# A change to a kernel

A Trainium2 kernel in raw Bass. Each change is traced through the code before it is run; then its result is given, and at the end why.

## The inputs

From the reference program:

~~~python
kernel_name = 'mk_sandwich_d1_jaxref_r4_087db0'
_drawn_inputs = setup_inputs
def setup_inputs(seed: int=0):
    np.random.seed(seed)
    _w = jnp.asarray
    def _L0_attn_setup():
        import jax, jax.numpy as jnp
        import numpy as np
        N_EMBED = 512
        N_HEAD = 16
        HEAD_DIM = N_EMBED // N_HEAD
        def _rotate(x):
            x1, x2 = jnp.split(x, 2, axis=-1)
            return jnp.concatenate((-x2, x1), axis=-1)
        key = jax.random.key(seed)
        k1, k2, k3 = jax.random.split(key, 3)
        B, T = (2, 512)
        x = jax.random.normal(k1, (B, T, N_EMBED), dtype=jnp.float32)
        w_attn = jax.random.normal(k2, ((N_HEAD + 2) * HEAD_DIM, N_EMBED), dtype=jnp.float32) * 0.02
        w_out = jax.random.normal(k3, (N_EMBED, N_EMBED), dtype=jnp.float32) * 0.02
        return {'x': x, 'w_attn': w_attn, 'w_out': w_out}
    _L0_attn_in = _L0_attn_setup()
    def _L0_ffn_setup():
        import jax, jax.numpy as jnp
        import numpy as np
        key = jax.random.key(seed)
        k1, k2, k3, k4 = jax.random.split(key, 4)
        B, S, D_IN, D_OUT = (4, 1024, 512, 512)
        x = jax.random.normal(k1, (B, S, D_IN), dtype=jnp.float32)
        weight = jax.random.normal(k2, (D_OUT, D_IN), dtype=jnp.float32) * 0.02
        scale_weight = jax.random.uniform(k3, (D_OUT,), dtype=jnp.float32, minval=0.5, maxval=1.5)
        bias = jax.random.normal(k4, (D_OUT,), dtype=jnp.float32) * 0.02
        return {'x': x, 'weight': weight, 'scale_weight': scale_weight, 'bias': bias}
    _L0_ffn_in = _L0_ffn_setup()
    _d = {'L0_attn_x': _L0_attn_in['x'], 'L0_attn_w_attn': _L0_attn_in['w_attn'], 'L0_attn_w_out': _L0_attn_in['w_out'], 'L0_ffn_weight': _L0_ffn_in['weight'], 'L0_ffn_scale_weight': _L0_ffn_in['scale_weight'], 'L0_ffn_bias': _L0_ffn_in['bias']}
    _x0 = _d['L0_attn_x']
    _d['L0_attn_x'] = jax.random.normal(jax.random.fold_in(jax.random.key(seed), 1), (1, 2048, 512), dtype=_x0.dtype)
    del _x0
    return _d
def setup_inputs(seed=0):
    import zlib
    import numpy as np
    out = dict(_drawn_inputs(seed))
    spreads = {}
    factors = {}
    for name, (base, spread) in spreads.items():
        noise = np.random.default_rng([zlib.crc32(name.encode()), seed]).standard_normal(out[name].shape)
        drawn = base * np.exp(spread * noise) if base else spread * noise
        out[name] = jnp.asarray(drawn.astype(out[name].dtype))
    for name, factor in factors.items():
        out[name] = (out[name] * factor).astype(out[name].dtype)
    return out
~~~

## The kernel

This version passes the check below. Parts that the changes do not touch are left out, as marked.

~~~python
from contextlib import ExitStack
import concourse.bass as bass
from concourse import mybir
F32 = mybir.dt.float32
F32R = mybir.dt.float32r
ALU = mybir.AluOpType
ACT = mybir.ActivationFunctionType
AX = mybir.AxisListType
P = 128
T = 2048
E = 512
D = 32
H = E // D
QKV = E + 2 * D
KE = E // P
TILES = T // P
QB = 512
NQB = T // QB
UT = QB // P
HG = P // D
NG = NQB * H // HG
KC = T // P
KB = T // QB
QROWS = 3 * D
MROW = QROWS
AROWS = QROWS + 2
SCALE = float(D) ** -0.5
EPS = 1e-5
PV_LAG = 4
PRING = 8
MAXUNITS = HG * UT * KB
MAX_PLAN = [0, 2, 6, 6, 3, 3, 6, 6, 6, 6, 6, 6, 6, 2, 0, 0]
assert sum(MAX_PLAN) == MAXUNITS and len(MAX_PLAN) == KC
TAKE_STEP = PV_LAG
FILLS = 3 * HG
def build(nc, x, w_qkv_t, w_out_t, w_ffn_t, ffn_scale, ffn_bias, cos, sin, eye, out):
    x_t = x.rearrange("b (t p) e -> p (b t) e", p=P)
    out_t = out.rearrange("b (t p) e -> p (b t) e", p=P)
    with ExitStack() as ctx:
        def sb(name, shape, dt=F32):
            return ctx.enter_context(nc.sbuf_tensor(name, shape, dt))
        def psum(name, shape):
            return ctx.enter_context(nc.psum_tensor(name, shape, F32))
        def sem(name):
            return ctx.enter_context(nc.semaphore(name))
        wout = sb("wout", [P, KE, E])
        wffn = sb("wffn", [P, KE, E])
        bias_b = sb("bias_b", [P, E])
# ... lines 49 to 57 left out
        k_op = sb("k_op", [AROWS, T], F32R)
        q_op = sb("q_op", [AROWS, 2, HG, QB], F32R)
        v_sb = sb("v_sb", [P, KC, D])
        probs = sb("probs", [P, PRING, HG * QB])
        pair_sum = sb("pair_sum", [P, 2, HG * QB])
        wqkv = pair_sum[:].rearrange("p b n -> p (b n)")[:, 0:KE * QKV].rearrange("p (k n) -> p k n", k=KE)
        max_part = sb("max_part", [P, HG * UT, KB])
        neg_max = sb("neg_max", [P, HG * UT])
        nm_hi = sb("nm_hi", [HG * UT, P], F32R)
        nm_lo = sb("nm_lo", [HG * UT, P], F32R)
        o_sb = sb("o_sb", [P, QB])
        den_sb = sb("den_sb", [P, QB])
        rden = sb("rden", [P, QB])
        def room(slot, n, size=E):
            return probs[:, slot, 0:n * size].rearrange("p (n e) -> p n e", n=n)
        x_in = [room(0, 4), room(1, 4)]
        xln = room(2, 4)
        xT = room(3, 2)
        q_rot = probs[:, 3, 2 * E:4 * E].rearrange("p (n e) -> p n e", n=2)
        rot_a = room(4, 1, E + D)[:, 0, :]
# ... lines 78 to 81 left out
        yn = probs[:, 2, 0:2 * E].rearrange("p (n e) -> p n e", n=2)
        xl2 = probs[:, 2, 2 * E:4 * E].rearrange("p (n e) -> p n e", n=2)
        x2T = probs[:, 3, 0:2 * E].rearrange("p (n e) -> p n e", n=2)
        zb = probs[:, 3, 2 * E:4 * E].rearrange("p (n e) -> p n e", n=2)
        att_t = room(4, 4)
        zn = probs[:, 5, 0:2 * E].rearrange("p (n e) -> p n e", n=2)
        o_t = probs[:, 5, 2 * E:4 * E].rearrange("p (n e) -> p n e", n=2)
        st_a = sb("st_a", [P, 4, 6])
        mv_a = sb("mv_a", [P, 4, 2])
        sd_a = sb("sd_a", [P, 4])
        rs_a = sb("rs_a", [P, 4])
        st_e = sb("st_e", [P, 3, 6])
        mv_e = sb("mv_e", [P, 3, 2, 2])
        sd_e = sb("sd_e", [P, 3, 2])
        rs_e = sb("rs_e", [P, 3, 2])
        nm_e = sb("nm_e", [P, 2])
        s_ps = psum("s_ps", [P, 2, 2 * QB])
        mx_ps = psum("mx_ps", [P, 2, QB])
        o_ps = psum("o_ps", [P, QB])
        den_ps = psum("den_ps", [P, QB])
        w_loaded = sem("w_loaded")
        t_loaded = sem("t_loaded")
        e_loaded = sem("e_loaded")
        x_loaded = [sem("x_loaded0"), sem("x_loaded1")]
# ... lines 106 to 108 left out
        stats_a = sem("stats_a")
        std_a = sem("std_a")
        normed = sem("normed")
        x_turned = sem("x_turned")
        xT_ready = sem("xT_ready")
        qkv_done = sem("qkv_done")
        v_taken = sem("v_taken")
# ... lines 116 to 120 left out
        mx_done = sem("mx_done")
        mx_reduced = sem("mx_reduced")
# ... lines 123 to 126 left out
        qk_done = sem("qk_done")
        exp_done = sem("exp_done")
# ... lines 129 to 132 left out
        den_taken = sem("den_taken")
# ... lines 134 to 138 left out
        y_stat = sem("y_stat")
# ... lines 140 to 148 left out
        x2_turned = sem("x2_turned")
        x2T_ready = sem("x2T_ready")
        z_done = sem("z_done")
        z_biased = sem("z_biased")
# ... lines 153 to 157 left out
        stored = [sem("stored0"), sem("stored1")]
        def wait(eng, s, n):
            if not isinstance(n, int) or n > 0:
                eng.wait_ge(s, n)
        def span(eng, first, last, end, body):
            for i in range(first):
                body(i)
            with eng.Fori(first, end - last) as i:
                body(i)
            for i in range(end - last, end):
                body(i)
        PAIRS = NG // 2
        SLOT_CHUNKS = NQB + 1
        def has(tile):
            return not isinstance(tile, int) or 0 <= tile < TILES
        block = ctx.enter_context(nc.Block())
        @block.sync
        def _(sp):
# ... lines 176 to 190 left out
            def fill(g, b):
                for h in range(HG):
                    rows = slice(h * D, (h + 1) * D)
                    for at, part in enumerate((q_hi, q_hi, q_lo)):
                        sp.dma_start(q_op[at * D:(at + 1) * D, b, h, :].bitcast(F32),
                                     part[rows, bass.ds(g, 1), :]).then_inc(q_filled[b], 16)
            def fill_max(g, b):
                wait(sp, neg_split, 2 * (g + 1))
                for at, part in enumerate((nm_hi, nm_lo)):
                    sp.dma_start(q_op[MROW + at:MROW + at + 1, b, :, :].rearrange("r h (u q) -> r (h u) q", u=UT)
                                 .bitcast(F32), part[:].bitcast(F32)).then_inc(m_filled, 16)
# ... lines 202 to 205 left out
            def turn(j):
                for b in range(2):
                    g = 2 * j + b
                    if isinstance(g, int) and g + 1 == NG:
                        break
                    wait(sp, qk_done, 2 * KC * g)
                    fill(g + 1, 1 - b)
                    fill_max(g + 1, 1 - b)
            span(sp, 1, 1, PAIRS, turn)
            sp.wait_ge(att_ready, NG)
            sp.wait_ge(pv_done, NG * KC)
            sp.wait_ge(pairs_summed, NG * KC // 2)
            def slots(j):
                for u in range(4):
# ... lines 220 to 233 left out
        def _(pool):
            nc.gpsimd.memset(ones[:], 1.0).then_inc(const_set, 1)
            nc.gpsimd.memset(eps[:], EPS).then_inc(const_set, 1)
            pool.wait_ge(const_set, 2)
            nc.gpsimd.memset(k_op[MROW:MROW + 2, :].bitcast(F32), 1.0).then_inc(const_set, 1)
            pool.wait_ge(e_loaded, 64)
            pool.wait_ge(const_set, 3)
            for k in range(KE):
                nc.gpsimd.tensor_tensor(wffn[:, k, :], wffn[:, k, :], scale_b[:], ALU.mult).then_inc(scaled, 1)
            def turn(j):
                for i in range(KC):
                    n = j * KC + i
                    wait(pool, exp_done, 4 * n + 4)
                    wait(pool, den_done, n - 1)
                    c = 2 * i % PRING
                    nc.gpsimd.tensor_tensor(pair_sum[:, i % 2, :], probs[:, c, :], probs[:, c + 1, :],
                                            ALU.add).then_inc(pairs_summed, 1)
            span(pool, 1, 1, PAIRS, turn)
            def slots(j):
                for u in range(4):
                    s = 4 * j + u
                    if has(s - 1):
                        t, r = s - 1, (u - 1) % 4
                        pool.wait_ge(y_normed, t + 1)
                        pool.wait_ge(xe_loaded[r], 16 * ((j if r < 3 else j - 1) + 1))
                        wait(pool, xl2_ready, t - 3)
                        wait(pool, o_ready, t - 3)
                        nc.gpsimd.tensor_tensor(x1[:, r, :], xe_in[:, r, :], yn[:, (u - 1) % 2, :],
                                                ALU.add).then_inc(x1_ready, 1)
                    if has(s - 4):
                        pool.wait_ge(zn_ready, s - 3)
                        wait(pool, stored[u % 2], 16 * (2 * j - 2 + u // 2))
                        nc.gpsimd.tensor_tensor(o_t[:, u % 2, :], x1[:, u, :], zn[:, u % 2, :],
                                                ALU.add).then_inc(o_ready, 1)
            span(pool, 1, 1, SLOT_CHUNKS, slots)
        @block.scalar
        def _(act):
            act.wait_ge(const_set, 3)
            def chunk(j):
                act.wait_ge(stats_a, j + 1)
                nc.scalar.activation(sd_a[:], mv_a[:, :, 1], ACT.Sqrt, bias=eps[:, 0:1]).then_inc(std_a, 1)
                def take_xT(u):
                    t = 4 * j + u
                    act.wait_ge(x_turned, t + 1)
                    wait(act, qkv_done, t - 1)
                    nc.scalar.activation(xT[:, u % 2, :], mx_ps[:, u % 2, :], ACT.Copy).then_inc(xT_ready, 1)
                def take_v(u):
                    t = 4 * j + u
                    act.wait_ge(qkv_done, t + 1)
                    nc.scalar.activation(v_sb[:, bass.ds(t, 1), :],
                                         s_ps[:, u % 2, E + D:QKV].unsqueeze(1), ACT.Copy).then_inc(v_taken, 1)
                def take_hi(u):
                    t = 4 * j + u
                    act.wait_ge(q_turned, t + 1)
                    nc.scalar.activation(q_hi[:, bass.ds(4 * j, 4), u * P:(u + 1) * P].bitcast(F32R),
                                         o_ps[:].rearrange("p (q n) -> p q n", q=KE), ACT.Copy).then_inc(hi_taken, 1)
                    nc.scalar.activation(k_op[0:QROWS, bass.ds(t * P, P)],
                                         den_ps[0:QROWS, 0:P], ACT.Copy).then_inc(hi_taken, 1)
                take_xT(0)
                take_xT(1)
                take_v(0)
                take_xT(2)
                take_v(1)
                take_hi(0)
                take_xT(3)
                take_v(2)
                take_hi(1)
                take_v(3)
                take_hi(2)
                take_hi(3)
            span(act, 1, 0, NQB, chunk)
            act.wait_ge(lo_taken, 2 * TILES)
            act.wait_ge(q_turned, TILES)
            def turn(j):
                for i in range(2 * KC):
                    b, c = divmod(i, KC)
                    if c == TAKE_STEP and not (isinstance(j, int) and j == 0 and b == 0):
                        act.wait_ge(den_done, (2 * j + b) * KC // 2)
                        wait(act, den_inv, 2 * j + b - 1)
                        nc.scalar.activation(den_sb[:], den_ps[:], ACT.Copy).then_inc(den_taken, 1)
                    n = j * 2 * KC + i
                    for p in range(2):
                        act.wait_ge(qk_done, 2 * n + p + 1)
                        if p == 0:
                            wait(act, pv_done, n - PRING + 1)
                            wait(act, pairs_summed, j * KC + (i // 2 - PRING // 2 + 1))
                        nc.scalar.activation(probs[:, i % PRING, p * 2 * QB:(p + 1) * 2 * QB], s_ps[:, p, :],
                                             ACT.Exp, scale=SCALE).then_inc(exp_done, 1)
            span(act, 1, 1, PAIRS, turn)
            act.wait_ge(den_done, NG * KC // 2)
            act.wait_ge(den_inv, NG - 1)
            nc.scalar.activation(den_sb[:], den_ps[:], ACT.Copy).then_inc(den_taken, 1)
            def std(stat, done, k, t, r):
                act.wait_ge(stat, t + 1)
                nc.scalar.activation(sd_e[:, k, r:r + 1], mv_e[:, k, r, 1:2], ACT.Sqrt,
                                     bias=eps[:, 0:1]).then_inc(done, 1)
            def slots(j):
                for u in range(4):
                    s = 4 * j + u
                    if has(s - 1):
                        std(y_stat, y_std, 0, s - 1, (u - 1) % 2)
                    if has(s - 2):
                        std(x1_stat, x1_std, 1, s - 2, u % 2)
                    if has(s - 3):
                        act.wait_ge(x2_turned, s - 2)
                        wait(act, z_done, s - 4)
                        nc.scalar.activation(x2T[:, (u - 3) % 2, :], mx_ps[:, (u - 3) % 2, :],
                                             ACT.Copy).then_inc(x2T_ready, 1)
                    if has(s - 4):
                        std(z_stat, z_std, 2, s - 4, u % 2)
                    if has(s - 1):
                        act.wait_ge(y_coef, s)
                        wait(act, x1_ready, s - 2)
                        nc.scalar.activation(yn[:, (u - 1) % 2, :], s_ps[:, (u - 1) % 2, 0:E], ACT.Identity,
                                             bias=nm_e[:, (u - 1) % 2:(u - 1) % 2 + 1],
                                             scale=rs_e[:, 0, (u - 1) % 2:(u - 1) % 2 + 1]).then_inc(y_normed, 1)
            span(act, 1, 1, SLOT_CHUNKS, slots)
        @block.vector
        def _(dve):
            dve.wait_ge(t_loaded, 48)
            CHUNK_STEPS = 3 + 1 + 4 * 4
            def chunk_pair(i):
                for b in range(2):
                    j = 2 * i + b
                    own = [CHUNK_STEPS * j]
                    def step(ins):
                        own[0] = own[0] + 1
                        ins.then_inc(dve_step, 1)
                    def settle():
                        dve.wait_ge(dve_step, own[0])
                    dve.wait_ge(x_loaded[b], 16 * (i + 1))
                    for u in range(4):
                        nc.vector.bn_stats(st_a[:, u, :], x_in[b][:, u, :])
                    nc.vector.drain()
                    for u in range(4):
                        ins = nc.vector.bn_aggr(mv_a[:, u, :], st_a[:, u, :])
                        if u < 3:
                            step(ins)
                        else:
                            ins.then_inc(stats_a, 1)
                    dve.wait_ge(std_a, j + 1)
                    step(nc.vector.reciprocal(rs_a[:], sd_a[:]))
                    settle()
                    for u in range(4):
                        wait(dve, x_turned, 4 * j + u - 3)
                        nc.vector.tensor_scalar(xln[:, u, :], x_in[b][:, u, :], mv_a[:, u, 0:1], rs_a[:, u:u + 1],
                                                ALU.subtract, ALU.mult).then_inc(normed, 1)
                    def rotate(u):
                        t = 4 * j + u
                        n = H + 1
                        src = s_ps[:, u % 2, 0:E + D].rearrange("p (h two d) -> p h two d", two=2, d=D // 2)
                        ra = rot_a.rearrange("p (h d) -> p h d", d=D)
                        rb = rot_b.rearrange("p (h two d) -> p h two d", two=2, d=D // 2)
                        cs = cos_sb[:, bass.ds(t, 1), :].to_broadcast([P, n, D])
                        sn = sin_sb[:, bass.ds(t, 1), :]
                        dve.wait_ge(qkv_done, t + 1)
                        dve.wait_ge(v_taken, t + 1)
                        settle()
                        step(nc.vector.tensor_tensor(
                            ra, s_ps[:, u % 2, 0:E + D].rearrange("p (h d) -> p h d", d=D), cs, ALU.mult))
                        for half in range(2):
                            step(nc.vector.tensor_tensor(
                                rb[:, :, half, :], src[:, :, 1 - half, :],
                                sn[:, :, half * D // 2:(half + 1) * D // 2].to_broadcast([P, n, D // 2]), ALU.mult))
                        settle()
                        wait(dve, q_turned, t - 1)
                        step(nc.vector.tensor_tensor(q_rot[:, u % 2, :], rot_a[:, 0:E], rot_b[:, 0:E], ALU.add))
                        nc.vector.tensor_tensor(k3[:, u % 2, :].rearrange("p (n d) -> p n d", n=3),
                                                rot_a[:, E:E + D].unsqueeze(1).to_broadcast([P, 3, D]),
                                                rot_b[:, E:E + D].unsqueeze(1).to_broadcast([P, 3, D]),
                                                ALU.add).then_inc(rotated, 1)
                        settle()
                        dve.wait_ge(rotated, t + 1)
                    def take_lo(u):
                        t = 4 * j + u
                        dve.wait_ge(hi_taken, 2 * t + 2)
                        at = (slice(None), bass.ds(4 * j, 4), slice(u * P, (u + 1) * P))
                        nc.vector.tensor_tensor(q_lo[at].bitcast(F32R), o_ps[:].rearrange("p (q n) -> p q n", q=KE),
                                                q_hi[at], ALU.subtract).then_inc(lo_taken, 1)
                        kl = k_op[D:2 * D, bass.ds(t * P, P)]
                        nc.vector.tensor_tensor(kl, den_ps[D:2 * D, 0:P], kl.bitcast(F32),
                                                ALU.subtract).then_inc(lo_taken, 1)
                    rotate(0)
                    rotate(1)
                    rotate(2)
                    take_lo(0)
                    rotate(3)
                    take_lo(1)
                    take_lo(2)
                    take_lo(3)
            span(dve, 1, 0, NQB // 2, chunk_pair)
            def reduce_units(g, first, count):
                for k in range(first, first + count):
                    n = g * MAXUNITS + k
                    dve.wait_ge(mx_done, n + 1)
                    nc.vector.tensor_reduce(max_part[:, k // KB, k % KB:k % KB + 1], mx_ps[:, k % 2, :], AX.X,
                                            ALU.max).then_inc(mx_reduced, 1)
            def negate(g):
                dve.wait_ge(mx_reduced, (g + 1) * MAXUNITS)
                wait(dve, neg_turned, g)
                nc.vector.tensor_reduce(neg_max[:], max_part[:], AX.X, ALU.max, negate=True).then_inc(neg_ready, 1)
            def split(g):
                dve.wait_ge(neg_turned, g + 1)
# ... lines 437 to 457 left out
            def turn(j):
                for b in range(2):
                    g = 2 * j + b
                    more = not (isinstance(g, int) and g + 1 == NG)
                    before = not (isinstance(g, int) and g == 0)
                    first = 0
                    for c in range(KC):
                        if c == TAKE_STEP and before:
                            take(g - 1)
                        if more:
                            reduce_units(g + 1, first, MAX_PLAN[c])
                            first += MAX_PLAN[c]
                            if MAX_PLAN[c] and first == MAXUNITS:
                                negate(g + 1)
                                split(g + 1)
                        if c == TAKE_STEP and before:
                            invert(g - 1)
                        if c == TAKE_STEP + 1 and before:
                            finish(g - 1)
# ... lines 477 to 480 left out
            def stats(src, k, r, stat, t):
                nc.vector.bn_stats(st_e[:, k, :], src)
                nc.vector.drain()
                nc.vector.bn_aggr(mv_e[:, k, r, :], st_e[:, k, :]).then_inc(stat, 1)
# ... lines 485 to 487 left out
            def slots(j):
                for u in range(4):
                    s = 4 * j + u
                    if has(s - 1):
                        t, r = s - 1, (u - 1) % 2
                        dve.wait_ge(y_done, t + 1)
                        wait(dve, y_normed, t - 1)
                        stats(s_ps[:, r, 0:E], 0, r, y_stat, t)
                    if has(s - 2):
                        t, r = s - 2, u % 2
                        dve.wait_ge(x1_ready, t + 1)
                        wait(dve, xl2_ready, t - 1)
                        stats(x1[:, (u - 2) % 4, :], 1, r, x1_stat, t)
                    if has(s - 4):
                        t, r = s - 4, u % 2
                        dve.wait_ge(z_done, t + 1)
                        wait(dve, zn_ready, t)
                        nc.vector.tensor_tensor(zb[:, r, :], s_ps[:, r, E:2 * E], bias_b[:], ALU.add).then_inc(z_biased, 1)
                        dve.wait_ge(z_biased, t + 1)
                        stats(zb[:, r, :], 2, r, z_stat, t)
                    if has(s - 1):
                        t, r = s - 1, (u - 1) % 2
                        dve.wait_ge(y_std, t + 1)
                        nc.vector.reciprocal(rs_e[:, 0, r:r + 1], sd_e[:, 0, r:r + 1]).then_inc(y_inv, 1)
                        dve.wait_ge(y_inv, t + 1)
                        nc.vector.tensor_scalar(nm_e[:, r:r + 1], mv_e[:, 0, r, 0:1], rs_e[:, 0, r:r + 1], -1.0,
# ... lines 514 to 530 left out
        def _(pe):
            def turn_tile(dst, src):
                for k in range(KE):
                    last = nc.tensor.transpose(dst[:, k * P:(k + 1) * P], src[:, k * P:(k + 1) * P], ident[:])
                return last
            pe.wait_ge(t_loaded, 48)
            pe.wait_ge(w_loaded, 16)
            def chunk(j):
                def turn_x(u):
                    t = 4 * j + u
                    pe.wait_ge(normed, t + 1)
                    wait(pe, xT_ready, t - 1)
                    turn_tile(mx_ps[:, u % 2, :], xln[:, u, :]).then_inc(x_turned, 1)
                def project(u):
                    t = 4 * j + u
                    pe.wait_ge(xT_ready, t + 1)
                    wait(pe, rotated, t - 1)
                    wait(pe, v_taken, t - 1)
                    for cols in (slice(0, E), slice(E, QKV)):
                        for k in range(KE):
                            last = nc.tensor.matmul(s_ps[:, u % 2, cols], xT[:, u % 2, k * P:(k + 1) * P],
                                                    wqkv[:, k, cols], start=(k == 0), stop=(k == KE - 1))
                    last.then_inc(qkv_done, 1)
                def turn_qk(u):
                    t = 4 * j + u
                    pe.wait_ge(rotated, t + 1)
                    wait(pe, lo_taken, 2 * t)
                    turn_tile(o_ps[:], q_rot[:, u % 2, :])
                    nc.tensor.transpose(den_ps[0:QROWS, 0:P], k3[:, u % 2, :], ident[:]).then_inc(q_turned, 1)
                turn_x(0)
                turn_x(1)
                project(0)
                turn_x(2)
                project(1)
                turn_qk(0)
                turn_x(3)
                project(2)
                turn_qk(1)
                project(3)
                turn_qk(2)
                turn_qk(3)
            span(pe, 1, 0, NQB, chunk)
            def max_units(g, b, first, count):
                for k in range(first, first + count):
                    h, u, kb = k // (UT * KB), k // KB % UT, k % KB
                    n = g * MAXUNITS + k
                    wait(pe, mx_reduced, n - 1)
                    nc.tensor.matmul(mx_ps[:, k % 2, :], q_op[0:QROWS, b, h, u * P:(u + 1) * P],
                                     k_op[0:QROWS, kb * QB:(kb + 1) * QB], start=True, stop=True).then_inc(mx_done, 1)
            def turn_max(g):
                pe.wait_ge(neg_ready, g + 1)
                nc.tensor.transpose(mx_ps[0:HG * UT, 0, 0:P], neg_max[:], ident[:]).then_inc(neg_turned, 1)
            def scores(n, b, c, p):
                wait(pe, exp_done, 2 * n + p - 1)
                for h in (2 * p, 2 * p + 1):
                    last = nc.tensor.matmul(s_ps[:, p, (h % 2) * QB:(h % 2 + 1) * QB], k_op[:, c * P:(c + 1) * P],
                                            q_op[:, b, h, :], start=True, stop=True)
                last.then_inc(qk_done, 1)
            def weighted_sum(n, c):
                pe.wait_ge(exp_done, 2 * n + 2)
                for h in range(HG):
                    last = nc.tensor.matmul(o_ps[h * D:(h + 1) * D, :], v_sb[:, c, :],
                                            probs[:, c % PRING, h * QB:(h + 1) * QB],
                                            start=(c == 0), stop=(c == KC - 1))
                last.then_inc(pv_done, 1)
            def total(n, i):
                pe.wait_ge(pairs_summed, n + 1)
                for h in range(HG):
                    last = nc.tensor.matmul(den_ps[h * D:(h + 1) * D, :], ones[:],
                                            pair_sum[:, i % 2, h * QB:(h + 1) * QB],
                                            start=(i == 0), stop=(i == KC // 2 - 1))
                last.then_inc(den_done, 1)
            def lagged(g, c):
                if c == 0:
                    wait(pe, o_taken, g)
                    wait(pe, den_taken, g)
                weighted_sum(g * KC + c, c)
                if c % 2:
                    total(g * (KC // 2) + c // 2, c // 2)
            pe.wait_ge(const_set, 3)
            pe.wait_ge(lo_taken, 2 * TILES)
            pe.wait_ge(hi_taken, 2 * TILES)
            pe.wait_ge(q_filled[0], 16 * FILLS)
            max_units(0, 0, 0, MAXUNITS)
            turn_max(0)
            def turn(j):
                for b in range(2):
                    g = 2 * j + b
                    more = not (isinstance(g, int) and g + 1 == NG)
                    first = 0
                    pe.wait_ge(m_filled, 32 * (g + 1))
                    for c in range(KC):
                        scores(g * KC + c, b, c, 0)
                        count = MAX_PLAN[c] if more else 0
                        if count and first == 0:
                            pe.wait_ge(q_filled[1 - b], 16 * FILLS * (j + 1 + b))
                            pe.wait_ge(neg_split, 2 * (g + 1))
                        max_units(g + 1, 1 - b, first, count // 2)
                        scores(g * KC + c, b, c, 1)
                        max_units(g + 1, 1 - b, first + count // 2, count - count // 2)
                        first += count
                        if count and first == MAXUNITS:
                            turn_max(g + 1)
                        if c >= PV_LAG:
                            lagged(g, c - PV_LAG)
                        elif not (isinstance(g, int) and g == 0):
                            lagged(g - 1, KC + c - PV_LAG)
            span(pe, 1, 1, PAIRS, turn)
            for c in range(KC - PV_LAG, KC):
                lagged(NG - 1, c)
            pe.wait_ge(scaled, KE)
            pe.wait_ge(e_loaded, 64)
            def slots(j):
                for u in range(4):
                    s = 4 * j + u
                    if has(s - 3):
                        t = s - 3
                        pe.wait_ge(xl2_ready, t + 1)
                        wait(pe, x2T_ready, t - 1)
                        turn_tile(mx_ps[:, (u - 3) % 2, :], xl2[:, (u - 3) % 2, :]).then_inc(x2_turned, 1)
                    if has(s):
                        pe.wait_ge(att_loaded[u], 16 * (j + 1))
                        wait(pe, y_normed, s - 1)
                        for k in range(KE):
                            last = nc.tensor.matmul(s_ps[:, u % 2, 0:E], att_t[:, u, k * P:(k + 1) * P],
                                                    wout[:, k, :], start=(k == 0), stop=(k == KE - 1))
                        last.then_inc(y_done, 1)
                    if has(s - 3):
                        t, r = s - 3, (u - 3) % 2
                        pe.wait_ge(x2T_ready, t + 1)
                        wait(pe, z_biased, t - 1)
                        for k in range(KE):
                            last = nc.tensor.matmul(s_ps[:, r, E:2 * E], x2T[:, r, k * P:(k + 1) * P],
                                                    wffn[:, k, :], start=(k == 0), stop=(k == KE - 1))
                        last.then_inc(z_done, 1)
            span(pe, 1, 1, SLOT_CHUNKS, slots)
def kernel(**inputs):
# ... lines 668 to 674 left out
    def by_tile(a):
        return np.ascontiguousarray(a.reshape(TILES, P, D).transpose(1, 0, 2))
# ... lines 677 to 688 left out
    args = [nc.dram_tensor(n, a.shape, mybir.dt.from_np(a.dtype), kind="ExternalInput").ap() for n, a in arrays.items()]
    out = nc.dram_tensor("out", (1, T, E), F32, kind="ExternalOutput").ap()
# ... lines 691 to 694 left out
~~~

## The check

Each version is built for the chip and then run in the instruction-level simulator with its race detector on. The run must end, and the outputs must be finite and agree with the reference within bounds. A version can fail by a data race, a semaphore race, a deadlock, NaN or inf, wrong values, a read of memory that it has not written, or a refusal by the build. The simulator fills memory that was never written with NaN and refuses most reads of bytes that still belong to an earlier tile. The race detector takes semaphore waits and drains, with what follows from them, as order. Queue order serves between TensorE's matmuls and transposes, except in the row-tile case below; on another engine it does not order a compute instruction's write after an earlier compute instruction's read, whatever the distance. It also counts as data races, when nothing orders them, two engines on one PSUM bank and 32-partition quadrant, reads included; two matmuls from different row tiles of one tiling mode into one bank and quadrant; and two Pool instructions in which different Q7 cores both read or both write the same 16 partitions, the cores being counted from each operand's start partition. A wait on an engine's compute instruction covers its earlier compute instructions. Most reads of SBUF or PSUM bytes last written under another tensor's name are refused, padding included.

## Change 1, to the kernel above

~~~diff
--- before.py
+++ after.py
@@ -28,8 +28,8 @@
 EPS = 1e-5
 PV_LAG = 4
 PRING = 8
-MAXUNITS = HG * UT * KB
-MAX_PLAN = [0, 2, 6, 6, 3, 3, 6, 6, 6, 6, 6, 6, 6, 2, 0, 0]
+MAXUNITS = HG * UT * KB // 2
+MAX_PLAN = [0, 1, 3, 3, 2, 2, 3, 3, 3, 3, 3, 3, 2, 1, 0, 0]
 assert sum(MAX_PLAN) == MAXUNITS and len(MAX_PLAN) == KC
 TAKE_STEP = PV_LAG
 FILLS = 3 * HG
@@ -61,7 +61,7 @@
         probs = sb("probs", [P, PRING, HG * QB])
         pair_sum = sb("pair_sum", [P, 2, HG * QB])
         wqkv = pair_sum[:].rearrange("p b n -> p (b n)")[:, 0:KE * QKV].rearrange("p (k n) -> p k n", k=KE)
-        max_part = sb("max_part", [P, HG * UT, KB])
+        max_part = sb("max_part", [P, HG * UT, KB // 2])
         neg_max = sb("neg_max", [P, HG * UT])
         nm_hi = sb("nm_hi", [HG * UT, P], F32R)
         nm_lo = sb("nm_lo", [HG * UT, P], F32R)
@@ -71,7 +71,7 @@
         def room(slot, n, size=E):
             return probs[:, slot, 0:n * size].rearrange("p (n e) -> p n e", n=n)
         x_in = [room(0, 4), room(1, 4)]
-        xln = room(2, 4)
+        xln = [room(2, 4), room(6, 4)]
         xT = room(3, 2)
         q_rot = probs[:, 3, 2 * E:4 * E].rearrange("p (n e) -> p n e", n=2)
         rot_a = room(4, 1, E + D)[:, 0, :]
@@ -95,8 +95,8 @@
         sd_e = sb("sd_e", [P, 3, 2])
         rs_e = sb("rs_e", [P, 3, 2])
         nm_e = sb("nm_e", [P, 2])
-        s_ps = psum("s_ps", [P, 2, 2 * QB])
-        mx_ps = psum("mx_ps", [P, 2, QB])
+        s_ps = psum("s_ps", [P, 2, QB])
+        mx_ps = psum("mx_ps", [P, 2, 2 * QB])
         o_ps = psum("o_ps", [P, QB])
         den_ps = psum("den_ps", [P, QB])
         w_loaded = sem("w_loaded")
@@ -162,8 +162,9 @@
         def span(eng, first, last, end, body):
             for i in range(first):
                 body(i)
-            with eng.Fori(first, end - last) as i:
-                body(i)
+            if end - last > first:
+                with eng.Fori(first, end - last) as i:
+                    body(i)
             for i in range(end - last, end):
                 body(i)
         PAIRS = NG // 2
@@ -208,7 +209,7 @@
                     g = 2 * j + b
                     if isinstance(g, int) and g + 1 == NG:
                         break
-                    wait(sp, qk_done, 2 * KC * g)
+                    wait(sp, qk_done, HG * KC * g)
                     fill(g + 1, 1 - b)
                     fill_max(g + 1, 1 - b)
             span(sp, 1, 1, PAIRS, turn)
@@ -243,7 +244,7 @@
             def turn(j):
                 for i in range(KC):
                     n = j * KC + i
-                    wait(pool, exp_done, 4 * n + 4)
+                    wait(pool, exp_done, 2 * HG * (n + 1))
                     wait(pool, den_done, n - 1)
                     c = 2 * i % PRING
                     nc.gpsimd.tensor_tensor(pair_sum[:, i % 2, :], probs[:, c, :], probs[:, c + 1, :],
@@ -276,12 +277,12 @@
                     t = 4 * j + u
                     act.wait_ge(x_turned, t + 1)
                     wait(act, qkv_done, t - 1)
-                    nc.scalar.activation(xT[:, u % 2, :], mx_ps[:, u % 2, :], ACT.Copy).then_inc(xT_ready, 1)
+                    nc.scalar.activation(xT[:, u % 2, :], s_ps[:, u % 2, :], ACT.Copy).then_inc(xT_ready, 1)
                 def take_v(u):
                     t = 4 * j + u
                     act.wait_ge(qkv_done, t + 1)
                     nc.scalar.activation(v_sb[:, bass.ds(t, 1), :],
-                                         s_ps[:, u % 2, E + D:QKV].unsqueeze(1), ACT.Copy).then_inc(v_taken, 1)
+                                         mx_ps[:, u % 2, E + D:QKV].unsqueeze(1), ACT.Copy).then_inc(v_taken, 1)
                 def take_hi(u):
                     t = 4 * j + u
                     act.wait_ge(q_turned, t + 1)
@@ -312,12 +313,12 @@
                         wait(act, den_inv, 2 * j + b - 1)
                         nc.scalar.activation(den_sb[:], den_ps[:], ACT.Copy).then_inc(den_taken, 1)
                     n = j * 2 * KC + i
-                    for p in range(2):
-                        act.wait_ge(qk_done, 2 * n + p + 1)
-                        if p == 0:
+                    for h in range(HG):
+                        act.wait_ge(qk_done, HG * n + h + 1)
+                        if h == 0:
                             wait(act, pv_done, n - PRING + 1)
                             wait(act, pairs_summed, j * KC + (i // 2 - PRING // 2 + 1))
-                        nc.scalar.activation(probs[:, i % PRING, p * 2 * QB:(p + 1) * 2 * QB], s_ps[:, p, :],
+                        nc.scalar.activation(probs[:, i % PRING, h * QB:(h + 1) * QB], s_ps[:, h % 2, :],
                                              ACT.Exp, scale=SCALE).then_inc(exp_done, 1)
             span(act, 1, 1, PAIRS, turn)
             act.wait_ge(den_done, NG * KC // 2)
@@ -337,51 +338,53 @@
                     if has(s - 3):
                         act.wait_ge(x2_turned, s - 2)
                         wait(act, z_done, s - 4)
-                        nc.scalar.activation(x2T[:, (u - 3) % 2, :], mx_ps[:, (u - 3) % 2, :],
+                        nc.scalar.activation(x2T[:, (u - 3) % 2, :], s_ps[:, (u - 3) % 2, :],
                                              ACT.Copy).then_inc(x2T_ready, 1)
                     if has(s - 4):
                         std(z_stat, z_std, 2, s - 4, u % 2)
                     if has(s - 1):
                         act.wait_ge(y_coef, s)
                         wait(act, x1_ready, s - 2)
-                        nc.scalar.activation(yn[:, (u - 1) % 2, :], s_ps[:, (u - 1) % 2, 0:E], ACT.Identity,
+                        nc.scalar.activation(yn[:, (u - 1) % 2, :], mx_ps[:, (u - 1) % 2, 0:E], ACT.Identity,
                                              bias=nm_e[:, (u - 1) % 2:(u - 1) % 2 + 1],
                                              scale=rs_e[:, 0, (u - 1) % 2:(u - 1) % 2 + 1]).then_inc(y_normed, 1)
             span(act, 1, 1, SLOT_CHUNKS, slots)
         @block.vector
         def _(dve):
             dve.wait_ge(t_loaded, 48)
-            CHUNK_STEPS = 3 + 1 + 4 * 4
+            NORM_STEPS = 3 + 1
+            CHUNK_STEPS = NORM_STEPS + 4 * 4
             def chunk_pair(i):
                 for b in range(2):
                     j = 2 * i + b
-                    own = [CHUNK_STEPS * j]
+                    own = [0 if isinstance(j, int) and j == 0 else CHUNK_STEPS * j + NORM_STEPS]
                     def step(ins):
                         own[0] = own[0] + 1
                         ins.then_inc(dve_step, 1)
                     def settle():
                         dve.wait_ge(dve_step, own[0])
-                    dve.wait_ge(x_loaded[b], 16 * (i + 1))
-                    for u in range(4):
-                        nc.vector.bn_stats(st_a[:, u, :], x_in[b][:, u, :])
-                    nc.vector.drain()
-                    for u in range(4):
-                        ins = nc.vector.bn_aggr(mv_a[:, u, :], st_a[:, u, :])
-                        if u < 3:
-                            step(ins)
-                        else:
-                            ins.then_inc(stats_a, 1)
-                    dve.wait_ge(std_a, j + 1)
-                    step(nc.vector.reciprocal(rs_a[:], sd_a[:]))
-                    settle()
-                    for u in range(4):
-                        wait(dve, x_turned, 4 * j + u - 3)
-                        nc.vector.tensor_scalar(xln[:, u, :], x_in[b][:, u, :], mv_a[:, u, 0:1], rs_a[:, u:u + 1],
-                                                ALU.subtract, ALU.mult).then_inc(normed, 1)
+                    def normalise(i, b):
+                        dve.wait_ge(x_loaded[b], 16 * (i + 1))
+                        for u in range(4):
+                            nc.vector.bn_stats(st_a[:, u, :], x_in[b][:, u, :])
+                        nc.vector.drain()
+                        for u in range(4):
+                            ins = nc.vector.bn_aggr(mv_a[:, u, :], st_a[:, u, :])
+                            if u < 3:
+                                step(ins)
+                            else:
+                                ins.then_inc(stats_a, 1)
+                        dve.wait_ge(std_a, 2 * i + b + 1)
+                        step(nc.vector.reciprocal(rs_a[:], sd_a[:]))
+                        settle()
+                        wait(dve, x_turned, 4 * (2 * i + b) - 4)
+                        for u in range(4):
+                            nc.vector.tensor_scalar(xln[b][:, u, :], x_in[b][:, u, :], mv_a[:, u, 0:1],
+                                                    rs_a[:, u:u + 1], ALU.subtract, ALU.mult).then_inc(normed, 1)
                     def rotate(u):
                         t = 4 * j + u
                         n = H + 1
-                        src = s_ps[:, u % 2, 0:E + D].rearrange("p (h two d) -> p h two d", two=2, d=D // 2)
+                        src = mx_ps[:, u % 2, 0:E + D].rearrange("p (h two d) -> p h two d", two=2, d=D // 2)
                         ra = rot_a.rearrange("p (h d) -> p h d", d=D)
                         rb = rot_b.rearrange("p (h two d) -> p h two d", two=2, d=D // 2)
                         cs = cos_sb[:, bass.ds(t, 1), :].to_broadcast([P, n, D])
@@ -390,7 +393,7 @@
                         dve.wait_ge(v_taken, t + 1)
                         settle()
                         step(nc.vector.tensor_tensor(
-                            ra, s_ps[:, u % 2, 0:E + D].rearrange("p (h d) -> p h d", d=D), cs, ALU.mult))
+                            ra, mx_ps[:, u % 2, 0:E + D].rearrange("p (h d) -> p h d", d=D), cs, ALU.mult))
                         for half in range(2):
                             step(nc.vector.tensor_tensor(
                                 rb[:, :, half, :], src[:, :, 1 - half, :],
@@ -413,20 +416,24 @@
                         kl = k_op[D:2 * D, bass.ds(t * P, P)]
                         nc.vector.tensor_tensor(kl, den_ps[D:2 * D, 0:P], kl.bitcast(F32),
                                                 ALU.subtract).then_inc(lo_taken, 1)
+                    if isinstance(i, int) and j == 0:
+                        normalise(0, 0)
                     rotate(0)
                     rotate(1)
+                    if not (isinstance(i, int) and j == NQB - 1):
+                        normalise(i + b, 1 - b)
                     rotate(2)
                     take_lo(0)
                     rotate(3)
                     take_lo(1)
                     take_lo(2)
                     take_lo(3)
-            span(dve, 1, 0, NQB // 2, chunk_pair)
+            span(dve, 1, 1, NQB // 2, chunk_pair)
             def reduce_units(g, first, count):
                 for k in range(first, first + count):
                     n = g * MAXUNITS + k
                     dve.wait_ge(mx_done, n + 1)
-                    nc.vector.tensor_reduce(max_part[:, k // KB, k % KB:k % KB + 1], mx_ps[:, k % 2, :], AX.X,
+                    nc.vector.tensor_reduce(max_part[:, k // 2, k % 2:k % 2 + 1], mx_ps[:, k % 2, :], AX.X,
                                             ALU.max).then_inc(mx_reduced, 1)
             def negate(g):
                 dve.wait_ge(mx_reduced, (g + 1) * MAXUNITS)
@@ -492,7 +499,7 @@
                         t, r = s - 1, (u - 1) % 2
                         dve.wait_ge(y_done, t + 1)
                         wait(dve, y_normed, t - 1)
-                        stats(s_ps[:, r, 0:E], 0, r, y_stat, t)
+                        stats(mx_ps[:, r, 0:E], 0, r, y_stat, t)
                     if has(s - 2):
                         t, r = s - 2, u % 2
                         dve.wait_ge(x1_ready, t + 1)
@@ -502,7 +509,7 @@
                         t, r = s - 4, u % 2
                         dve.wait_ge(z_done, t + 1)
                         wait(dve, zn_ready, t)
-                        nc.vector.tensor_tensor(zb[:, r, :], s_ps[:, r, E:2 * E], bias_b[:], ALU.add).then_inc(z_biased, 1)
+                        nc.vector.tensor_tensor(zb[:, r, :], mx_ps[:, r, E:2 * E], bias_b[:], ALU.add).then_inc(z_biased, 1)
                         dve.wait_ge(z_biased, t + 1)
                         stats(zb[:, r, :], 2, r, z_stat, t)
                     if has(s - 1):
@@ -535,12 +542,12 @@
                 return last
             pe.wait_ge(t_loaded, 48)
             pe.wait_ge(w_loaded, 16)
-            def chunk(j):
+            def chunk(j, b):
                 def turn_x(u):
                     t = 4 * j + u
                     pe.wait_ge(normed, t + 1)
                     wait(pe, xT_ready, t - 1)
-                    turn_tile(mx_ps[:, u % 2, :], xln[:, u, :]).then_inc(x_turned, 1)
+                    turn_tile(s_ps[:, u % 2, :], xln[b][:, u, :]).then_inc(x_turned, 1)
                 def project(u):
                     t = 4 * j + u
                     pe.wait_ge(xT_ready, t + 1)
@@ -548,7 +555,7 @@
                     wait(pe, v_taken, t - 1)
                     for cols in (slice(0, E), slice(E, QKV)):
                         for k in range(KE):
-                            last = nc.tensor.matmul(s_ps[:, u % 2, cols], xT[:, u % 2, k * P:(k + 1) * P],
+                            last = nc.tensor.matmul(mx_ps[:, u % 2, cols], xT[:, u % 2, k * P:(k + 1) * P],
                                                     wqkv[:, k, cols], start=(k == 0), stop=(k == KE - 1))
                     last.then_inc(qkv_done, 1)
                 def turn_qk(u):
@@ -569,25 +576,30 @@
                 project(3)
                 turn_qk(2)
                 turn_qk(3)
-            span(pe, 1, 0, NQB, chunk)
-            def max_units(g, b, first, count):
-                for k in range(first, first + count):
-                    h, u, kb = k // (UT * KB), k // KB % UT, k % KB
-                    n = g * MAXUNITS + k
-                    wait(pe, mx_reduced, n - 1)
-                    nc.tensor.matmul(mx_ps[:, k % 2, :], q_op[0:QROWS, b, h, u * P:(u + 1) * P],
-                                     k_op[0:QROWS, kb * QB:(kb + 1) * QB], start=True, stop=True).then_inc(mx_done, 1)
+            def chunk_pair(i):
+                for b in range(2):
+                    chunk(2 * i + b, b)
+            span(pe, 1, 0, NQB // 2, chunk_pair)
+            def max_half(g, b, k2):
+                k, half = divmod(k2, 2)
+                h, u, kb = k // (2 * UT), k // 2 % UT, k % 2
+                if half == 0:
+                    wait(pe, mx_reduced, g * MAXUNITS + k - 1)
+                keys = (kb * 2 + half) * QB
+                mm = nc.tensor.matmul(mx_ps[:, k % 2, half * QB:(half + 1) * QB],
+                                      q_op[0:QROWS, b, h, u * P:(u + 1) * P], k_op[0:QROWS, keys:keys + QB],
+                                      start=True, stop=True)
+                if half == 1:
+                    mm.then_inc(mx_done, 1)
             def turn_max(g):
                 pe.wait_ge(neg_ready, g + 1)
                 nc.tensor.transpose(mx_ps[0:HG * UT, 0, 0:P], neg_max[:], ident[:]).then_inc(neg_turned, 1)
-            def scores(n, b, c, p):
-                wait(pe, exp_done, 2 * n + p - 1)
-                for h in (2 * p, 2 * p + 1):
-                    last = nc.tensor.matmul(s_ps[:, p, (h % 2) * QB:(h % 2 + 1) * QB], k_op[:, c * P:(c + 1) * P],
-                                            q_op[:, b, h, :], start=True, stop=True)
-                last.then_inc(qk_done, 1)
+            def scores(n, b, c, h):
+                wait(pe, exp_done, HG * n + h - 1)
+                nc.tensor.matmul(s_ps[:, h % 2, :], k_op[:, c * P:(c + 1) * P], q_op[:, b, h, :],
+                                 start=True, stop=True).then_inc(qk_done, 1)
             def weighted_sum(n, c):
-                pe.wait_ge(exp_done, 2 * n + 2)
+                pe.wait_ge(exp_done, HG * (n + 1))
                 for h in range(HG):
                     last = nc.tensor.matmul(o_ps[h * D:(h + 1) * D, :], v_sb[:, c, :],
                                             probs[:, c % PRING, h * QB:(h + 1) * QB],
@@ -603,15 +615,18 @@
             def lagged(g, c):
                 if c == 0:
                     wait(pe, o_taken, g)
-                    wait(pe, den_taken, g)
                 weighted_sum(g * KC + c, c)
+            def lagged_total(g, c):
                 if c % 2:
+                    if c == 1:
+                        wait(pe, den_taken, g)
                     total(g * (KC // 2) + c // 2, c // 2)
             pe.wait_ge(const_set, 3)
             pe.wait_ge(lo_taken, 2 * TILES)
             pe.wait_ge(hi_taken, 2 * TILES)
             pe.wait_ge(q_filled[0], 16 * FILLS)
-            max_units(0, 0, 0, MAXUNITS)
+            for k2 in range(2 * MAXUNITS):
+                max_half(0, 0, k2)
             turn_max(0)
             def turn(j):
                 for b in range(2):
@@ -620,21 +635,28 @@
                     first = 0
                     pe.wait_ge(m_filled, 32 * (g + 1))
                     for c in range(KC):
-                        scores(g * KC + c, b, c, 0)
-                        count = MAX_PLAN[c] if more else 0
+                        count = 2 * MAX_PLAN[c] if more else 0
                         if count and first == 0:
                             pe.wait_ge(q_filled[1 - b], 16 * FILLS * (j + 1 + b))
                             pe.wait_ge(neg_split, 2 * (g + 1))
-                        max_units(g + 1, 1 - b, first, count // 2)
-                        scores(g * KC + c, b, c, 1)
-                        max_units(g + 1, 1 - b, first + count // 2, count - count // 2)
-                        first += count
-                        if count and first == MAXUNITS:
+                        if c >= PV_LAG:
+                            late = (g, c - PV_LAG)
+                        else:
+                            late = (g - 1, KC + c - PV_LAG) if not (isinstance(g, int) and g == 0) else None
+                        given = 0
+                        for at in range(HG + 2):
+                            if at < HG:
+                                scores(g * KC + c, b, c, at)
+                            elif late and at == HG:
+                                lagged(*late)
+                            elif late:
+                                lagged_total(*late)
+                            for _ in range(count * (at + 1) // (HG + 2) - given):
+                                max_half(g + 1, 1 - b, first)
+                                first += 1
+                            given = count * (at + 1) // (HG + 2)
+                        if count and first == 2 * MAXUNITS:
                             turn_max(g + 1)
-                        if c >= PV_LAG:
-                            lagged(g, c - PV_LAG)
-                        elif not (isinstance(g, int) and g == 0):
-                            lagged(g - 1, KC + c - PV_LAG)
             span(pe, 1, 1, PAIRS, turn)
             for c in range(KC - PV_LAG, KC):
                 lagged(NG - 1, c)
@@ -647,12 +669,12 @@
                         t = s - 3
                         pe.wait_ge(xl2_ready, t + 1)
                         wait(pe, x2T_ready, t - 1)
-                        turn_tile(mx_ps[:, (u - 3) % 2, :], xl2[:, (u - 3) % 2, :]).then_inc(x2_turned, 1)
+                        turn_tile(s_ps[:, (u - 3) % 2, :], xl2[:, (u - 3) % 2, :]).then_inc(x2_turned, 1)
                     if has(s):
                         pe.wait_ge(att_loaded[u], 16 * (j + 1))
                         wait(pe, y_normed, s - 1)
                         for k in range(KE):
-                            last = nc.tensor.matmul(s_ps[:, u % 2, 0:E], att_t[:, u, k * P:(k + 1) * P],
+                            last = nc.tensor.matmul(mx_ps[:, u % 2, 0:E], att_t[:, u, k * P:(k + 1) * P],
                                                     wout[:, k, :], start=(k == 0), stop=(k == KE - 1))
                         last.then_inc(y_done, 1)
                     if has(s - 3):
@@ -660,7 +682,7 @@
                         pe.wait_ge(x2T_ready, t + 1)
                         wait(pe, z_biased, t - 1)
                         for k in range(KE):
-                            last = nc.tensor.matmul(s_ps[:, r, E:2 * E], x2T[:, r, k * P:(k + 1) * P],
+                            last = nc.tensor.matmul(mx_ps[:, r, E:2 * E], x2T[:, r, k * P:(k + 1) * P],
                                                     wffn[:, k, :], start=(k == 0), stop=(k == KE - 1))
                         last.then_inc(z_done, 1)
             span(pe, 1, 1, SLOT_CHUNKS, slots)
~~~

### Trace

1. Hunks in order.
 - Constants: MAXUNITS 64 to 32, new MAX_PLAN; max_part's last dim 4 to 2.
 - xln becomes two rooms, probs slots 2 and 6.
 - s_ps shrinks to [P,2,512] and mx_ps grows to [P,2,1024].
 - span omits an empty Fori.
 - sync and Pool thresholds on qk_done and exp_done follow HG.
 - ACT: take_xT, take_v, exp, x2T and yn swap s_ps and mx_ps; exp goes per head.
 - DVE: CHUNK_STEPS is split, `own` starts differently, the normalisation becomes `normalise(i, b)` called between rotate(1) and rotate(2) for the next chunk; rotate, reduce_units and the epilogue read mx_ps; span becomes (1, 1, 2).
 - PE: chunk(j, b) in pairs, turn_x into s_ps, project into mx_ps, max_half, per-head scores, lagged and lagged_total split, turn's inner loop rewritten, epilogue swapped.

2. Constants. The new plan sums 0+1+3+3=7, +2+2=11, +3·6=29, +2+1=32, and 4·4·4//2 = 32, with 16 entries; the assert holds. PSUM: s_ps 2 banks, mx_ps 4, o_ps 1, den_ps 1, total 8 banks of 2 KiB, the same total as before. The Trainium skill's PSUM page gives eight banks and one bank per matmul; project's slices 0:512 and 512:576 each stay in one bank of mx_ps, and max_half's halves are one bank each.

3. span on DVE: span(dve, 1, 1, 2) runs body(0), skips Fori(1, 1) through `if end - last > first`, and runs body(1). Both i are ints, so j takes 0, 1, 2, 3 as ints. Does dve_step still agree with `own`? Chunk 0 does 4 (normalise) + 8 + 4 + 8 = 24 steps. Chunk 1 starts with 20·1+4 = 24. Chunk 1 adds 8+4+8 = 20, giving 44 = 20·2+4. Chunk 3 starts at 64 and makes 16. The counts match on every trip.

4. Which chunk does the moved normalise serve? For j=2i+b the call is `normalise(i + b, 1 - b)`, with index 2(i+b)+1-b = 2i+b+1 = j+1. So in j=0 it handles chunk 1, in j=1 it handles chunk 2, and j=3 skips it. Its x_turned wait is 4(j+1)-4 = 4j, so xln[b], last read by chunk j-1's transposes, is free: chunk j-1 completes 4j transposes. That buffer reuse is ordered.

5. Reuse of statistics. The second normalise writes st_a after bn_aggr of chunk 0 read it: three bn_aggr are covered by `settle()` at dve_step 4, the fourth by std_a>=1, since ACT waits on stats_a. mv_a is rewritten after `nc.vector.drain()`, past the tensor_scalars that read it. ACT's first sqrt read mv_a before std_a=1. No fault there.

6. normalise also contains a cross-engine wait: `dve.wait_ge(std_a, 2 * i + b + 1)`. For the call inside chunk 0 that is std_a >= 2. Who increments std_a a second time, and when? Only ACT's line `nc.scalar.activation(sd_a[:], ...).then_inc(std_a, 1)`, at the head of ACT's chunk(j), after `act.wait_ge(stats_a, j + 1)`. No hunk alters these two lines, and ACT still uses span(act, 1, 0, NQB, chunk). So the second sqrt runs as the first instruction of ACT's chunk 1, behind all of chunk 0 on ACT's in-order queue: take_xT(0), take_xT(1), take_v(0), take_xT(2), take_v(1), take_hi(0), take_xT(3), take_v(2), take_hi(1), take_v(3), take_hi(2), take_hi(3).

7. Can ACT finish chunk 0 while DVE is held at std_a >= 2? Running chunk 0:
 - DVE: normalise(0,0) gives stats_a=1, gets std_a=1, normed=4. It then does rotate(0) and rotate(1).
 - PE: turn_x(0), turn_x(1), project(0) after xT_ready>=1, turn_x(2) after xT_ready>=1, project(1) after xT_ready>=2, turn_qk(0) after rotated>=1 (its lo_taken threshold is 0, skipped). q_turned=1.
 - ACT: take_xT 0 to 2, take_v(0), take_v(1), take_hi(0) on q_turned>=1; hi_taken=2.
 - PE: turn_x(3) on xT_ready>=2; project(2) on xT_ready>=3, rotated>=1, v_taken>=1; qkv_done=3.
 - ACT: take_xT(3), take_v(2) on qkv_done>=3, then take_hi(1), which waits q_turned>=2.
 - PE: turn_qk(1) has rotated>=2, but also `wait(pe, lo_taken, 2 * t)` with t=1, so lo_taken>=2.
 - lo_taken is incremented only by DVE's take_lo, and take_lo(0) comes after rotate(2), which stands after normalise in DVE's program.

8. So is there any other path to lo_taken=2? None: DVE is the only incrementer in the printed code, with two increments per take_lo. After rotate(1) DVE has done x_loaded[1], bn_stats, drain and bn_aggr (stats_a=2, dve_step 15), and sits at std_a>=2 with std_a=1. ACT sits at q_turned>=2 with q_turned=1. PE sits at lo_taken>=2 with lo_taken=0. The circle is DVE on ACT's chunk 1 sqrt, ACT on PE's turn_qk(1), PE on DVE's take_lo(0). stats_a=2 is already satisfied but ACT has not reached its wait. Even past take_hi(1), take_hi(2) would need rotated>=3, also behind the same DVE wait. In the version before, normalise of chunk 1 followed take_lo(3) of chunk 0, so ACT was released first.

9. Does a different fault come before that stall? Up to it: turn_x(2) overwrites s_ps bank 0 after xT_ready>=1, so ACT's copy is done. project(2) overwrites mx_ps[:,0] after rotated>=1 and v_taken>=1; rotate's PSUM readers finish under `settle()` before the q_rot add and `rotated`. xT slot 0 is rewritten by take_xT(2) after qkv_done>=1. xln[1] in slot 6 is not yet written, since its tensor_scalar is behind the stalled wait. Lines 78 to 81, with rot_b and other views, are left out; slot 6 cannot matter before the stall.

10. Remaining places, briefly. max_half keeps `mx_reduced, g*MAXUNITS+k-1` for a two-bank unit, with mx_done on the second half, and the DVE column k//2, k%2 fits h*UT+u and kb. Scores wait HG*n+h-1, which frees s_ps[h%2] two heads back. den_taken moves to c==1, still before the first total. The thresholds 2*HG*(n+1) and HG*KC*g match four increments per chunk. None of these is reached.

11. Forecast: the run stops in chunk 0 on every schedule, with DVE on std_a, ACT on q_turned and PE on lo_taken. The printed lines decide it, and the omitted ones on sync (load_x) do not increment any of the three as far as printed uses go. A deadlock is expected.

Verdict before the run: it deadlocks (chance of passing: 3 in 100).

### Result

The version deadlocked.

~~~text
DeadlockException: Deadlock detected!
simulate(): machine quiescent with 29 timeline(s) still parked — deadlock:
  core 0 I-2442: parked on SemWait { wait: SyncWait { sync_type: semaphore, id: 109, ant_name: Some("std_a"), wait_mode: sem_ge_imm, wait_value: Some(2), wait_reg: None }, receive_overhead_ns: 7 }
  core 0 I-3685: parked on SemWait { wait: SyncWait { sync_type: semaphore, id: 118, ant_name: Some("lo_taken"), wait_mode: sem_ge_imm, wait_value: Some(2), wait_reg: None }, receive_overhead_ns: 29 }
[cut]
~~~

## Trying a fix

Steps 6 to 8 already found this. I-2442 parked on `std_a` at 2 is DVE inside the moved `normalise`; I-3685 parked on `lo_taken` at 2 is PE's `turn_qk(1)`. The message is cut before ACT's wait. A repair must issue chunk j+1's Sqrt within ACT's chunk j, before `take_hi(1)`.

~~~diff
--- before.py
+++ after.py
@@ -272,6 +272,9 @@
             act.wait_ge(const_set, 3)
             def chunk(j):
-                act.wait_ge(stats_a, j + 1)
-                nc.scalar.activation(sd_a[:], mv_a[:, :, 1], ACT.Sqrt, bias=eps[:, 0:1]).then_inc(std_a, 1)
+                def take_std(m):
+                    act.wait_ge(stats_a, m + 1)
+                    nc.scalar.activation(sd_a[:], mv_a[:, :, 1], ACT.Sqrt, bias=eps[:, 0:1]).then_inc(std_a, 1)
+                if isinstance(j, int) and j == 0:
+                    take_std(0)
                 def take_xT(u):
                     t = 4 * j + u
@@ -297,4 +300,6 @@
                 take_v(1)
                 take_hi(0)
+                if not (isinstance(j, int) and j == NQB - 1):
+                    take_std(j + 1)
                 take_xT(3)
                 take_v(2)
@@ -303,5 +308,5 @@
                 take_hi(2)
                 take_hi(3)
-            span(act, 1, 0, NQB, chunk)
+            span(act, 1, 1, NQB, chunk)
             act.wait_ge(lo_taken, 2 * TILES)
             act.wait_ge(q_turned, TILES)
~~~

After `take_hi(0)` the Sqrt needs only `stats_a` at j+2, which DVE reaches after `rotate(1)`; that needs `take_v(1)` and earlier work, so the circle opens. The `sd_a` rewrite follows the old `reciprocal` through `stats_a`. ACT's last chunk is now an integer trip and issues no fifth Sqrt, leaving four. The main risk is a hidden second fault: probs slot 6 may overlap a view on left-out lines 78 to 81, and the attention loop was never reached. Chance of passing: 77 in 100.

The patched version deadlocked.

~~~text
DeadlockException: Deadlock detected!
simulate(): machine quiescent with 37 timeline(s) still parked — deadlock:
  The program has branches, so an instruction said to be still to come may never run.
  Core 0: ACT is stuck at I-2305 (EventSemaphore, just before kernel.py:331): den_done (Sem131) is 126 and must be >= 128. Everything found on this core that adds to it has run; PE I-6652 (Matmult, kernel.py:616) is the last in program order.
  Core 0: PE is stuck at I-6676 (Matmult, kernel.py:682): att_loaded0 (Sem140) is 0 and must be >= 16. SP I-253 (DMACopy, kernel.py:227) would a
~~~

### A second try, on top of the first

The first fault is gone: all four chunks and the attention loop ran, and another slip, hidden behind it, now shows. ACT waits `den_done` at `NG * KC // 2` = 16 * 16 // 2 = 128, but the count ends at 126. Change 1 moved `total` out of `lagged` into `lagged_total`, and gave only the loop in PE's `turn` the second call. The tail over c = 12 to 15 still calls `lagged(NG - 1, c)` alone, so the totals for odd c, 13 and 15, are never issued: 128 - 2 = 126. ACT never writes the last `den_sb`, and PE goes on to the epilogue and sticks on `att_loaded0`, 0 of 16; that text is cut. The repair must issue both totals there. Lowering ACT's threshold would leave the last denominators incomplete.

~~~diff
--- before.py
+++ after.py
@@ -666,4 +666,5 @@
             for c in range(KC - PV_LAG, KC):
                 lagged(NG - 1, c)
+                lagged_total(NG - 1, c)
             pe.wait_ge(scaled, KE)
             pe.wait_ge(e_loaded, 64)
~~~

With totals at c = 13 and 15, `den_done` reaches 128, ACT takes the last denominators and the final group can finish. Both totals wait only on `pairs_summed`, at 127 and 128, which Pool reaches without them: its last pair needs `den_done` at 126. No other printed call of `lagged` lacks its partner. The remaining risk is the epilogue, which has not run with swapped `s_ps` and `mx_ps`; its printed waits still cover each bank. Chance of passing: 88 in 100.

The patched version passed the check.

The runs confirm both cures in the simulator; the patched version was not run on a chip. It keeps all that the change set out to do, and the waits it adds close no circle. "must issue" in the first cause is too strong: it holds only while `normalise` stands before `take_lo(0)`.

## Why change 1 failed

The rule is in-order queues plus semaphore counts, from the code: a wait can be met only if nothing ahead of its increment, in the other engine's program, needs work behind the wait. Before the change, chunk 1's normalisation stood after `take_lo(3)`, which kept that. On a chip the semaphores would hang alike. The second fault's rule is that a threshold needs its full number of increments from every caller; the old `lagged` made both calls itself.

The trace in hindsight. Steps 6 to 8 decided the first deadlock, and they hold. Step 10 looked at the split of `lagged` and `lagged_total` but missed that the tail after `turn` lost its two totals, a later deadlock in the same version, which the first try's run brought out. Step 1 wrongly lists exp among the ACT reads that swap `s_ps` and `mx_ps`: exp reads `s_ps` before and after the change, now one head at a time; the forecast did not rest on it. Nothing decisive rested on the left-out lines. The failing version stopped in chunk 0, so its run settled nothing about the attention loop or the epilogue; the patched version ran through both and passed.

To carry over. When one engine's stage is moved earlier, follow each cross-engine wait in it to the place of the increment in the other engine's program, and check that nothing ahead of that increment needs work behind the wait. When a helper is split in two, check every caller, the tail after the loop included.
